# Shorter per-user gather with the overflow rows packed into one shared 128-slot gather per user tile

A Trainium2 kernel in raw Bass, reviewed for correctness before it was run.

## The reference

~~~python
import numpy as np
import jax
import jax.numpy as jnp
def _softmax(x, axis=-1):
    return jax.nn.softmax(x, axis=axis)
def _gelu(x):
    return jax.nn.gelu(x, approximate=True)
def _silu(x):
    return jax.nn.silu(x)
def _sigmoid(x):
    return jax.nn.sigmoid(x)
def _layernorm(x, axis=-1, eps=1e-05):
    m = jnp.mean(x, axis=axis, keepdims=True)
    v = jnp.var(x, axis=axis, keepdims=True)
    return (x - m) / jnp.sqrt(v + eps)
def _scatter_add(tgt, idx, src, axis=0):
    return tgt.at[idx].add(src)
def _segment_sum(src, seg, n):
    return jax.ops.segment_sum(src, seg, n)
kernel_name = 'mk_rec_standalone_d1_rec_r8_a6f00c'
def setup_inputs(seed: int=0):
    np.random.seed(seed)
    _w = jnp.asarray
    def _rec_inputs():
        import jax
        import jax.numpy as jnp
        _rk = jax.random.key(seed)
        r_sequence_ids = jax.random.randint(jax.random.fold_in(_rk, 1), (1024, 200), 35, 109962, jnp.int32)
        return r_sequence_ids
    r_sequence_ids = _rec_inputs()
    def _L0_rec_setup():
        import jax, jax.numpy as jnp
        import numpy as np
        N_ITEMS = 12500
        HIDDEN = 512
        BATCH = 64
        SEQ = 200
        key = jax.random.key(seed)
        k1, k2, k3 = jax.random.split(key, 3)
        sequence_ids = jax.random.randint(k1, (BATCH, SEQ), 0, 13750, dtype=jnp.int64 if jax.config.jax_enable_x64 else jnp.int32)
        emb_table = jax.random.normal(k2, (N_ITEMS, HIDDEN), dtype=jnp.float32) * 0.02
        proj_w = jax.random.normal(k3, (HIDDEN, N_ITEMS), dtype=jnp.float32) * 0.02
        proj_b = jnp.zeros((N_ITEMS,), dtype=jnp.float32)
        return {'sequence_ids': sequence_ids, 'emb_table': emb_table, 'proj_w': proj_w, 'proj_b': proj_b}
    _L0_rec_all = _L0_rec_setup()
    _L0_rec_in = {k: v for k, v in _L0_rec_all.items() if k in ('emb_table', 'proj_w', 'proj_b')}
    del _L0_rec_all
    return {'r_sequence_ids': r_sequence_ids, 'L0_rec_emb_table': _L0_rec_in['emb_table'], 'L0_rec_proj_w': _L0_rec_in['proj_w'], 'L0_rec_proj_b': _L0_rec_in['proj_b']}
def reference(r_sequence_ids, L0_rec_emb_table, L0_rec_proj_w, L0_rec_proj_b):
    import jax
    import jax.numpy as jnp
    def _L0_rec_ref(sequence_ids, emb_table, proj_w, proj_b):
        import jax, jax.numpy as jnp
        import numpy as np
        N_ITEMS = 12500
        HIDDEN = 512
        BATCH = 64
        SEQ = 200
        valid = sequence_ids < emb_table.shape[0]
        safe_ids = jnp.where(valid, sequence_ids, 0)
        seq_emb = emb_table[safe_ids]
        seq_emb = seq_emb * valid[..., None].astype(seq_emb.dtype)
        denom = jnp.maximum(valid.sum(axis=1, keepdims=True).astype(seq_emb.dtype), 1.0)
        user_repr = seq_emb.sum(axis=1) / denom
        logits = user_repr @ proj_w + proj_b
        return logits
    y = _L0_rec_ref(r_sequence_ids, L0_rec_emb_table, L0_rec_proj_w, L0_rec_proj_b)
    return y
_drawn_inputs = setup_inputs
def setup_inputs(seed=0):
    import zlib
    import numpy as np
    out = dict(_drawn_inputs(seed))
    spreads = {'L0_rec_proj_b': (0.0, 0.1)}
    factors = {'L0_rec_emb_table': 2.918, 'L0_rec_proj_w': 2.914}
    for name, (base, spread) in spreads.items():
        noise = np.random.default_rng([zlib.crc32(name.encode()), seed]).standard_normal(out[name].shape)
        drawn = base * np.exp(spread * noise) if base else spread * noise
        out[name] = jnp.asarray(drawn.astype(out[name].dtype))
    for name, factor in factors.items():
        out[name] = (out[name] * factor).astype(out[name].dtype)
    return out
~~~

## The kernel before

This version passed the check below.

~~~python
import concourse.bass as bass
from concourse import mybir
from contextlib import ExitStack
def mean_embedding_projection(nc, ids, table, proj, bias, out, FAST=36,
                              JOIN=(0, 12, 19, 24, 28, 31, 34, 37)):
    F32, F32R = mybir.dt.float32, mybir.dt.float32r
    I32, U32 = mybir.dt.int32, mybir.dt.uint32
    ALU, ACT, AX = mybir.AluOpType, mybir.ActivationFunctionType, mybir.AxisListType
    P = 128
    USERS, SEQ = ids.shape
    ITEMS, HID = table.shape
    TILES = USERS // P
    K = HID // P
    TOP = 8
    BW = 500
    NB = ITEMS // BW
    BACK = 2
    TURNS = TOP // BACK
    LISTED = -(-FAST // TOP) * TOP
    ROUNDS = LISTED // TOP
    RAW, SPLIT, BIAS, ROWS, LISTS, BANKS = 2, 5, 6, 12, 2, 6
    CH = 3
    COLS = FAST * TILES
    GROUP, STAGE = 2, 6
    AGAIN = LISTED - FAST
    MORE = -(-(SEQ - FAST) // TOP)
    KEY_OPS = 4
    SORT_OPS = KEY_OPS + 2 * ROUNDS
    SORT_FIRST, SORT_NEXT = (12, 15, 18, 21, 24), (3, 6, 9, 12, 15)
    SPLIT_FIRST = (2, 5, 8, 11, 14)
    TURN_AHEAD, MEAN_AHEAD, SUM_AHEAD = 2, 5, 6
    assert NB * BW == ITEMS and FAST % ROWS == 0 and ROWS % CH == 0 and STAGE * GROUP * BW >= TILES * SEQ
    assert len(SORT_FIRST) == len(SORT_NEXT) == ROUNDS and len(SPLIT_FIRST) == SPLIT
    start = [max(0, q - (SPLIT - 1)) if t else 0 for t, q in enumerate(JOIN)]
    LOADS = start[-1] + NB
    steps = []
    for q in range(LOADS):
        for t in range(1, TILES):
            if JOIN[t] == q:
                steps += [(x, t, 1) for x in range(start[t], q)]
        here = [t for t in range(TILES) if JOIN[t] <= q < start[t] + NB]
        steps.append((q, here[0], len(here)))
    units = [(q, first + m) for q, first, n in steps for m in range(n)]
    UNITS = len(units)
    assert UNITS == TILES * NB
    first_unit = [min(r for r, (x, _) in enumerate(units) if x == q) for q in range(LOADS)]
    last_unit = [max(r for r, (x, _) in enumerate(units) if x == q) for q in range(LOADS)]
    joined = [min(r for r, (_, x) in enumerate(units) if x == t) for t in range(TILES)]
    stores, at = [], 0
    for q, first, n in steps:
        for m in range(0, n, GROUP):
            stores.append((at + m, q, first + m, min(GROUP, n - m)))
        at += n
    def column_due(c):
        t, j = divmod(c, FAST)
        begin, end = max(0, joined[t - 1] - MEAN_AHEAD + 1), joined[t] - SUM_AHEAD
        return begin + (end - begin) * j // (FAST - 1)
    split_due = [None] * SPLIT + [min(last_unit[q - SPLIT] + 1, first_unit[q] - 1) for q in range(SPLIT, LOADS)]
    w_view = proj.rearrange("(k p) n -> p k n", p=P)
    out_view = out.rearrange("(m p) n -> p m n", p=P)
    ids_view = ids.rearrange("(m p) s -> p m s", p=P)
    bias_view = bias.rearrange("(b n) -> b n", n=BW)
    ctx = ExitStack()
    with ctx:
        def sb(name, shape, dt):
            return ctx.enter_context(nc.sbuf_tensor(name, shape, dt))
        def sem(name):
            return ctx.enter_context(nc.semaphore(name))
        ids_sb = sb("ids_sb", [P, TILES, SEQ], I32)
        shift = sb("shift", [P, SEQ], F32)
        key = sb("key", [P, SEQ], F32)
        top = sb("top", [P, LISTED], F32)
        index = sb("index", [P, LISTS, LISTED], U32)
        count = sb("count", [P, TILES], F32)
        count1 = sb("count1", [P, TILES], F32)
        inv_count = sb("inv_count", [P, TILES], F32)
        limit = sb("limit", [P, MORE], I32)
        over = sb("over", [P, TILES, MORE], F32)
        ones = sb("ones", [P, 1], F32)
        zero = sb("zero", [P, 1], F32)
        hit = sb("hit", [1, TILES, MORE], F32)
        rounds_f = sb("rounds_f", [1, 2 * TILES], F32)
        need = sb("need", [1, 2 * TILES], I32)
        rows = sb("rows", [P, ROWS, HID], F32)
        mean = sb("mean", [P, HID], F32)
        ident = sb("ident", [P, P], F32)
        mean_hi = sb("mean_hi", [P, TILES, K * P], F32R)
        mean_lo = sb("mean_lo", [P, TILES, K * P], F32R)
        fb_key = sb("fb_key", [P, SEQ + AGAIN], F32)
        fb_top = sb("fb_top", [P, TOP], F32)
        fb_index = sb("fb_index", [P, TOP], U32)
        fb_rows = sb("fb_rows", [P, BACK, HID], F32)
        w_raw = sb("w_raw", [P, RAW, K, BW], F32)
        w_hi = sb("w_hi", [P, SPLIT, K, BW], F32R)
        w_lo = sb("w_lo", [P, SPLIT, K, BW], F32R)
        bias_sb = sb("bias_sb", [P, BIAS, BW], F32)
        stage = sb("stage", [P, STAGE, GROUP, BW], F32)
        valid = stage[:].rearrange("p g m n -> p (g m n)")[:, 0:TILES * SEQ].rearrange("p (t s) -> p t s", t=TILES)
        acc = ctx.enter_context(nc.psum_tensor("acc", [P, BANKS, 512], F32))
        turned = ctx.enter_context(nc.psum_tensor("turned", [P, K * P], F32))
        sums = ctx.enter_context(nc.psum_tensor("sums", [P, HID], F32))
        overs = turned[0:1]
        s_ids0 = sem("first_ids_loaded")
        s_ids = sem("ids_loaded")
        s_const = sem("constants_set")
        s_ident = sem("identity_built")
        s_sort = sem("sort_steps")
        s_index = sem("index_ready")
        s_count = sem("count_steps")
        s_overs = sem("overs_summed")
        s_need = sem("needs_ready")
        s_zeroed = sem("groups_zeroed")
        s_rows = [sem(f"rows_gathered{i}") for i in range(ROWS)]
        s_summed = sem("columns_summed")
        s_mean = sem("means_ready")
        s_turned = sem("means_turned")
        s_mean_hi = sem("mean_hi_ready")
        s_mean_lo = sem("mean_lo_ready")
        s_fb = [sem(f"branch_steps{t}") for t in range(TILES)]
        s_fb_go = sem("branch_index_ready")
        s_fb_rows = sem("branch_rows_gathered")
        s_pool_passed = sem("pool_passed")
        s_dve_passed = sem("dve_passed")
        s_raw = [sem(f"w_loaded{i}") for i in range(RAW)]
        s_bias = [sem(f"bias_loaded{i}") for i in range(BIAS)]
        s_w_hi = sem("w_hi_ready")
        s_w_lo = sem("w_lo_ready")
        s_product = sem("products_done")
        s_moved = sem("banks_freed")
        s_stored = [sem(f"stored{i}") for i in range(STAGE)]
        block = ctx.enter_context(nc.Block())
        def further(engine, t):
            return (engine.value_load(need[0:1, t + TILES:t + TILES + 1], min_val=0, max_val=MORE),
                    engine.value_load(need[0:1, t:t + 1], min_val=0, max_val=MORE * TILES))
        @block.sync
        def _(sp):
            def load_w(q):
                if q >= RAW:
                    sp.wait_ge(s_w_lo, q - RAW + 1)
                sp.dma_start(w_raw[:, q % RAW], w_view[:, :, bass.ts(q % NB, BW)]).then_inc(s_raw[q % RAW], 16)
            def load_bias(q):
                if q >= BIAS:
                    sp.wait_ge(s_moved, last_unit[q - BIAS] + 1)
                sp.dma_start(bias_sb[:, q % BIAS],
                             bias_view[q % NB:q % NB + 1].to_broadcast([P, BW])).then_inc(s_bias[q % BIAS], 16)
            def store(g):
                r, q, first, n = stores[g]
                sp.wait_ge(s_moved, r + n)
                sp.dma_start(out_view[:, first:first + n, bass.ts(q % NB, BW)],
                             stage[:, g % STAGE, 0:n]).then_inc(s_stored[g % STAGE], 16)
            sp.dma_start(ids_sb[:, 0], ids_view[:, 0]).then_inc(s_ids0, 16)
            sp.dma_start(ids_sb[:, 1:], ids_view[:, 1:]).then_inc(s_ids, 16)
            for q in range(RAW):
                load_w(q)
            for q in range(BIAS):
                load_bias(q)
            for q in range(RAW, SPLIT + RAW):
                load_w(q)
            for r in range(UNITS):
                for g in range(len(stores)):
                    if stores[g][0] + stores[g][3] - 1 == r:
                        store(g)
                for q in range(SPLIT + RAW, LOADS):
                    if split_due[q - RAW] == r:
                        load_w(q)
                for q in range(BIAS, LOADS):
                    if last_unit[q - BIAS] == r:
                        load_bias(q)
            for i in range(STAGE):
                sp.wait_ge(s_stored[i], 16 * len(range(i, len(stores), STAGE)))
        @block.gpsimd
        def _(pool):
            def alone():
                pool.sem_inc(s_pool_passed, 1)
            pool.memset(ident[:], 0.0).then_inc(s_ident, 1)
            pool.wait_ge(s_ident, 1)
            pool.affine_select(out=ident[:], in_=ident[:], compare_op=ALU.not_equal, fill=1.0, base=0,
                               pattern=[[-1, P]], channel_multiplier=1).then_inc(s_ident, 1)
            pool.iota(limit[:], pattern=[[TOP, MORE]], base=FAST, channel_multiplier=0).then_inc(s_ident, 1)
            def gather(dst, column):
                return pool.indirect_dma_start(
                    out=dst, out_offset=None, in_=table,
                    in_offset=bass.IndirectOffsetOnAxis(ap=column, axis=0),
                    bounds_check=ITEMS - 1, oob_is_err=False)
            for t in range(TILES):
                for j in range(FAST):
                    c = FAST * t + j
                    if j % TOP == 0:
                        pool.wait_ge(s_index, ROUNDS * t + j // TOP + 1)
                    if c % CH == 0:
                        pool.wait_ge(s_zeroed, c // CH + 1)
                        alone()
                    elif j % TOP == 0:
                        alone()
                    gather(rows[:, c % ROWS], index[:, t % LISTS, j:j + 1]).then_inc(s_rows[c % ROWS], 16)
                pool.wait_ge(s_need, 1)
                rounds, rounds_before = further(pool, t)
                with pool.If(rounds > 0):
                    with pool.Fori(0, rounds) as r:
                        for turn in range(TURNS):
                            pool.wait_ge(s_fb_go, TURNS * (rounds_before + r) + (turn + 1))
                            alone()
                            for c in range(BACK):
                                gather(fb_rows[:, c], fb_index[:, BACK * turn + c:BACK * turn + c + 1]).then_inc(
                                    s_fb_rows, 16)
        @block.scalar
        def _(act):
            def clear(g):
                c = CH * g
                if c >= ROWS:
                    act.wait_ge(s_summed, c - ROWS + CH)
                nc.scalar.activation(rows[:, c % ROWS:c % ROWS + CH].rearrange("p c d -> p (c d)"),
                                     zero[:, 0:1].to_broadcast([P, CH * HID]), ACT.Copy).then_inc(s_zeroed, 1)
            def w_high(q):
                if q >= SPLIT:
                    act.wait_ge(s_product, last_unit[q - SPLIT] + 1)
                act.wait_ge(s_raw[q % RAW], 16 * (q // RAW + 1))
                nc.scalar.activation(w_hi[:, q % SPLIT], w_raw[:, q % RAW], ACT.Copy).then_inc(s_w_hi, 1)
            def mean_high(t):
                act.wait_ge(s_turned, t + 1)
                nc.scalar.activation(mean_hi[:, t], turned[:], ACT.Copy).then_inc(s_mean_hi, 1)
            act.wait_ge(s_const, 1)
            ring = ROWS // CH
            for g in range(ring):
                clear(g)
            w_high(0)
            w_high(1)
            for g in range(FAST // CH):
                clear(g + ring)
                if 2 + g < SPLIT:
                    w_high(2 + g)
            mean_high(0)
            for r in range(UNITS):
                for q in range(SPLIT, LOADS):
                    if split_due[q] == r + 1:
                        w_high(q)
                for g in range(FAST // CH, COLS // CH - ring):
                    if column_due(CH * g + CH - 1) == r:
                        clear(g + ring)
                if r + TURN_AHEAD + 1 in joined[1:]:
                    mean_high(joined.index(r + TURN_AHEAD + 1))
        @block.vector
        def _(dve):
            def alone():
                dve.sem_inc(s_dve_passed, 1)
            def keys(dst, t, step, at):
                dve.tensor_scalar(shift[:], ids_sb[:, t], 0.0, float(ITEMS), ALU.is_lt, ALU.mult).then_inc(step, 1)
                dve.wait_ge(step, at + 1)
                dve.tensor_tensor(dst, shift[:], ids_sb[:, t], ALU.add).then_inc(step, 1)
                dve.wait_ge(step, at + 2)
                dve.tensor_scalar(dst, dst, 0.0, -1.0, ALU.max, ALU.mult).then_inc(step, 1)
                dve.wait_ge(step, at + 3)
                dve.tensor_scalar(dst, dst, float(ITEMS), 0.0, ALU.add, ALU.max).then_inc(step, 1)
                dve.wait_ge(step, at + 4)
            def sort(t, r):
                at = SORT_OPS * t
                if r == 0:
                    keys(key[:], t, s_sort, at)
                eight = top[:, TOP * r:TOP * (r + 1)]
                dve.max(eight, key[:]).then_inc(s_sort, 1)
                dve.wait_ge(s_sort, at + KEY_OPS + 2 * r + 1)
                dve.tensor_scalar(index[:, t % LISTS, TOP * r:TOP * (r + 1)], eight, -1.0, float(ITEMS),
                                  ALU.mult, ALU.add).then_inc(s_index, 1)
                dve.match_replace(key[:], eight, key[:], -1.0).then_inc(s_sort, 1)
                dve.wait_ge(s_sort, at + KEY_OPS + 2 * r + 2)
            def add_further(t):
                rounds, rounds_before = further(dve, t)
                with dve.If(rounds > 0):
                    keys(fb_key[:, 0:SEQ], t, s_fb[t], 0)
                    at = KEY_OPS
                    for r in range(ROUNDS):
                        dve.max(fb_top[:], fb_key[:, 0:SEQ]).then_inc(s_fb[t], 1)
                        dve.wait_ge(s_fb[t], at + 2 * r + 1)
                        dve.match_replace(fb_key[:, 0:SEQ], fb_top[:], fb_key[:, 0:SEQ], -1.0).then_inc(s_fb[t], 1)
                        dve.wait_ge(s_fb[t], at + 2 * r + 2)
                    at += 2 * ROUNDS + 1
                    dve.tensor_copy(fb_key[:, SEQ:], fb_top[:, TOP - AGAIN:]).then_inc(s_fb[t], 1)
                    dve.wait_ge(s_fb[t], at)
                    per_round = 2 * TURNS + 2
                    with dve.Fori(0, rounds) as r:
                        step = per_round * r + at
                        dve.max(fb_top[:], fb_key[:]).then_inc(s_fb[t], 1)
                        dve.wait_ge(s_fb[t], step + 1)
                        alone()
                        dve.match_replace(fb_key[:], fb_top[:], fb_key[:], -1.0).then_inc(s_fb[t], 1)
                        dve.tensor_scalar(fb_index[:], fb_top[:], -1.0, float(ITEMS), ALU.mult, ALU.add)
                        for turn in range(TURNS):
                            dve.memset(fb_rows[:], 0.0).then_inc(s_fb_go, 1)
                            done = TURNS * (rounds_before + r) + (turn + 1)
                            dve.wait_ge(s_fb_rows, 16 * BACK * done)
                            for c in range(BACK):
                                dve.tensor_tensor(sums[:], sums[:], fb_rows[:, c], ALU.add).then_inc(s_fb[t], 1)
                                dve.wait_ge(s_fb[t], step + (2 + BACK * turn + c + 1))
                            alone()
            def add_column(c):
                t, j = divmod(c, FAST)
                dve.wait_ge(s_rows[c % ROWS], 16 * (c // ROWS + 1))
                if j == 0:
                    if t:
                        dve.wait_ge(s_mean, t)
                    dve.tensor_copy(sums[:], rows[:, c % ROWS]).then_inc(s_summed, 1)
                else:
                    dve.wait_ge(s_summed, c)
                    dve.tensor_tensor(sums[:], sums[:], rows[:, c % ROWS], ALU.add).then_inc(s_summed, 1)
            def mean_of(t):
                dve.wait_ge(s_summed, FAST * (t + 1))
                add_further(t)
                if t:
                    dve.wait_ge(s_turned, t)
                dve.tensor_scalar(mean[:], sums[:], inv_count[:, t:t + 1], None, ALU.mult).then_inc(s_mean, 1)
            def mean_low(t):
                dve.wait_ge(s_mean_hi, t + 1)
                dve.tensor_tensor(mean_lo[:, t], turned[:], mean_hi[:, t].bitcast(F32), ALU.subtract).then_inc(
                    s_mean_lo, 1)
            def w_low(q):
                dve.wait_ge(s_w_hi, q + 1)
                dve.tensor_tensor(w_lo[:, q % SPLIT], w_raw[:, q % RAW], w_hi[:, q % SPLIT].bitcast(F32),
                                  ALU.subtract).then_inc(s_w_lo, 1)
            def move_out(r):
                q, _ = units[r]
                g = max(x for x in range(len(stores)) if stores[x][0] <= r)
                if r == first_unit[q]:
                    dve.wait_ge(s_bias[q % BIAS], 16 * (q // BIAS + 1))
                if r == stores[g][0] and g >= STAGE:
                    dve.wait_ge(s_stored[g % STAGE], 16 * (g // STAGE))
                dve.wait_ge(s_product, r + 1)
                dve.tensor_tensor(stage[:, g % STAGE, r - stores[g][0]], acc[:, r % BANKS, 0:BW],
                                  bias_sb[:, q % BIAS], ALU.add).then_inc(s_moved, 1)
            dve.memset(zero[:], 0.0).then_inc(s_const, 1)
            dve.memset(ones[:], 1.0).then_inc(s_const, 1)
            dve.wait_ge(s_ids0, 16)
            for r in range(ROUNDS):
                sort(0, r)
            dve.wait_ge(s_ids, 16)
            dve.tensor_scalar(valid, ids_sb[:], float(ITEMS), None, ALU.is_lt).then_inc(s_count, 1)
            dve.wait_ge(s_count, 1)
            dve.tensor_reduce(count[:], valid, AX.X, ALU.add).then_inc(s_count, 1)
            dve.wait_ge(s_count, 2)
            dve.wait_ge(s_ident, 3)
            dve.tensor_tensor(over[:], count[:].rearrange("p (t o) -> p t o", o=1).to_broadcast([P, TILES, MORE]),
                              limit[:].rearrange("p (o r) -> p o r", o=1).to_broadcast([P, TILES, MORE]),
                              ALU.is_gt).then_inc(s_count, 1)
            dve.tensor_scalar(count1[:], count[:], 1.0, None, ALU.max).then_inc(s_count, 1)
            dve.wait_ge(s_count, 4)
            dve.reciprocal(inv_count[:], count1[:]).then_inc(s_count, 1)
            for c in range(FAST):
                add_column(c)
                if c == 3:
                    dve.wait_ge(s_count, 5)
                    dve.wait_ge(s_overs, 1)
                    dve.tensor_scalar(hit[:].rearrange("o t r -> o (t r)"), overs[0:1, 0:TILES * MORE], 1.0, None,
                                      ALU.min).then_inc(s_count, 1)
                    dve.wait_ge(s_count, 6)
                    dve.memset(rounds_f[:, 0:1], 0.0)
                    for t in range(1, TILES):
                        dve.tensor_reduce(rounds_f[:, t:t + 1], hit[:, 0:t].rearrange("o t r -> o (t r)"), AX.X, ALU.add)
                    dve.tensor_reduce(rounds_f[:, TILES:], hit[:], AX.X, ALU.add).then_inc(s_count, 1)
                    dve.wait_ge(s_count, 7)
                    dve.tensor_copy(need[:], rounds_f[:]).then_inc(s_need, 1)
                    dve.wait_ge(s_need, 1)
                if c in SPLIT_FIRST:
                    w_low(SPLIT_FIRST.index(c))
                if c in SORT_FIRST:
                    sort(1, SORT_FIRST.index(c))
            mean_of(0)
            mean_low(0)
            for r in range(UNITS):
                move_out(r)
                for q in range(SPLIT, LOADS):
                    if split_due[q] == r:
                        w_low(q)
                for c in range(FAST, COLS):
                    if column_due(c) == r:
                        add_column(c)
                        t, j = divmod(c, FAST)
                        if j in SORT_NEXT and t + 1 < TILES:
                            sort(t + 1, SORT_NEXT.index(j))
                if r + MEAN_AHEAD in joined[1:]:
                    mean_of(joined.index(r + MEAN_AHEAD))
                if r + TURN_AHEAD + 1 in joined[1:]:
                    mean_low(joined.index(r + TURN_AHEAD + 1))
        @block.tensor
        def _(pe):
            def turn(t):
                pe.wait_ge(s_mean, t + 1)
                if t:
                    pe.wait_ge(s_mean_lo, t)
                for k in range(K):
                    last = nc.tensor.transpose(turned[:, k * P:(k + 1) * P], mean[:, k * P:(k + 1) * P], ident[:])
                last.then_inc(s_turned, 1)
            pe.wait_ge(s_count, 3)
            pe.wait_ge(s_const, 2)
            nc.tensor.matmul(overs[0:1, 0:TILES * MORE], ones[:], over[:].rearrange("p t r -> p (t r)"),
                             start=True, stop=True).then_inc(s_overs, 1)
            pe.wait_ge(s_ident, 2)
            pe.wait_ge(s_need, 1)
            turn(0)
            for r in range(UNITS):
                q, t = units[r]
                if r + TURN_AHEAD in joined[1:]:
                    turn(joined.index(r + TURN_AHEAD))
                if r == joined[t]:
                    pe.wait_ge(s_mean_lo, t + 1)
                if r == first_unit[q]:
                    pe.wait_ge(s_w_lo, q + 1)
                if r >= BANKS:
                    pe.wait_ge(s_moved, r - BANKS + 1)
                bank = acc[:, r % BANKS, 0:BW]
                for k in range(K):
                    hi, lo = (x[:, t, k * P:(k + 1) * P] for x in (mean_hi, mean_lo))
                    high, low = (x[:, q % SPLIT, k] for x in (w_hi, w_lo))
                    nc.tensor.matmul(bank, hi, high, start=k == 0, stop=False)
                    nc.tensor.matmul(bank, hi, low, start=False, stop=False)
                    last = nc.tensor.matmul(bank, lo, high, start=False, stop=k == K - 1)
                last.then_inc(s_product, 1)
_INS = ["r_sequence_ids", "L0_rec_emb_table", "L0_rec_proj_w", "L0_rec_proj_b"]
def kernel(**inputs):
    import numpy as _np
    import concourse.bacc as _bacc
    from concourse import mybir as _mybir
    from concourse.bass_utils import run_bass_kernel_spmd as _run
    nc = _bacc.Bacc("TRN2", target_bir_lowering=False, num_devices=1)
    arrays, args = {}, []
    for name in _INS:
        a = _np.ascontiguousarray(inputs[name])
        arrays[f"in_{name}_dram"] = a
        args.append(nc.dram_tensor(f"in_{name}_dram", a.shape, _mybir.dt.from_np(a.dtype), kind="ExternalInput").ap())
    shape = (arrays["in_r_sequence_ids_dram"].shape[0], arrays["in_L0_rec_proj_w_dram"].shape[1])
    args.append(nc.dram_tensor("out_0_dram", shape, _mybir.dt.float32, kind="ExternalOutput").ap())
    mean_embedding_projection(nc, *args)
    r = _run(nc, [arrays], core_ids=[0])
    return r.results[0]["out_0_dram"]
~~~

## The change

The kernel averages the embeddings of each user's valid ids and projects the means. This version cuts the per-user gather columns from 36 to 26. Ids ranked 26 to 39 go into 128 shared slots per user tile: prefix sums on TensorE assign the slots, a one-hot matrix lists them, one indirect gather fetches their rows, and a matmul adds those rows back to their users. A tile whose overflow exceeds 128 slots, or that has a user with more than 40 valid ids, keeps the old fallback loop. The projection schedule is retimed so that tiles join earlier.

~~~diff
--- before.py
+++ after.py
@@ -1,10 +1,10 @@
 import concourse.bass as bass
 from concourse import mybir
 from contextlib import ExitStack
-def mean_embedding_projection(nc, ids, table, proj, bias, out, FAST=36,
-                              JOIN=(0, 12, 19, 24, 28, 31, 34, 37)):
-    F32, F32R = mybir.dt.float32, mybir.dt.float32r
+def mean_embedding_projection(nc, ids, table, proj, bias, out, FAST=26,
+                              JOIN=(0, 11, 16, 20, 23, 25, 27, 29)):
+    F32, F32R, BF16 = mybir.dt.float32, mybir.dt.float32r, mybir.dt.bfloat16
     I32, U32 = mybir.dt.int32, mybir.dt.uint32
     ALU, ACT, AX = mybir.AluOpType, mybir.ActivationFunctionType, mybir.AxisListType
     P = 128
     USERS, SEQ = ids.shape
@@ -15,23 +15,27 @@
     BW = 500
     NB = ITEMS // BW
     BACK = 2
     TURNS = TOP // BACK
+    ROUNDS = 5
+    SORTED = ROUNDS * TOP
+    REST = SORTED - FAST
+    REST_AT = 18
     LISTED = -(-FAST // TOP) * TOP
-    ROUNDS = LISTED // TOP
-    RAW, SPLIT, BIAS, ROWS, LISTS, BANKS = 2, 5, 6, 12, 2, 6
-    CH = 3
+    RAW, SPLIT, BIAS, ROWS, LISTS, BANKS = 2, 5, 4, 12, 2, 6
+    CH = 2
     COLS = FAST * TILES
     GROUP, STAGE = 2, 6
     AGAIN = LISTED - FAST
     MORE = -(-(SEQ - FAST) // TOP)
     KEY_OPS = 4
     SORT_OPS = KEY_OPS + 2 * ROUNDS
-    SORT_FIRST, SORT_NEXT = (12, 15, 18, 21, 24), (3, 6, 9, 12, 15)
-    SPLIT_FIRST = (2, 5, 8, 11, 14)
-    TURN_AHEAD, MEAN_AHEAD, SUM_AHEAD = 2, 5, 6
-    assert NB * BW == ITEMS and FAST % ROWS == 0 and ROWS % CH == 0 and STAGE * GROUP * BW >= TILES * SEQ
-    assert len(SORT_FIRST) == len(SORT_NEXT) == ROUNDS and len(SPLIT_FIRST) == SPLIT
+    SORT_NEXT, SELECT_NEXT, LIST_NEXT, SLOTS_NEXT = (1, 3, 5, 7, 9), 11, 16, 21
+    SPLIT_FIRST = (0, 2, 4, 7, 10)
+    TURN_AHEAD, MEAN_AHEAD, REST_AHEAD, SUM_AHEAD = 2, 4, 5, 6
+    VALUES, PLACE, TOTALS, BEFORE = P, P + REST, 2 * P, 2 * P + 2 * TILES
+    assert NB * BW == ITEMS and FAST % CH == 0 and ROWS % CH == 0 and STAGE * GROUP * BW >= TILES * SEQ
+    assert len(SORT_NEXT) == ROUNDS and len(SPLIT_FIRST) == SPLIT and PLACE < TOTALS
     start = [max(0, q - (SPLIT - 1)) if t else 0 for t, q in enumerate(JOIN)]
     LOADS = start[-1] + NB
     steps = []
     for q in range(LOADS):
@@ -68,10 +72,10 @@
             return ctx.enter_context(nc.semaphore(name))
         ids_sb = sb("ids_sb", [P, TILES, SEQ], I32)
         shift = sb("shift", [P, SEQ], F32)
         key = sb("key", [P, SEQ], F32)
-        top = sb("top", [P, LISTED], F32)
-        index = sb("index", [P, LISTS, LISTED], U32)
+        top = sb("top", [P, SORTED], F32)
+        index = sb("index", [P, LISTS, SORTED], U32)
         count = sb("count", [P, TILES], F32)
         count1 = sb("count1", [P, TILES], F32)
         inv_count = sb("inv_count", [P, TILES], F32)
         limit = sb("limit", [P, MORE], I32)
@@ -80,8 +84,29 @@
         zero = sb("zero", [P, 1], F32)
         hit = sb("hit", [1, TILES, MORE], F32)
         rounds_f = sb("rounds_f", [1, 2 * TILES], F32)
         need = sb("need", [1, 2 * TILES], I32)
+        many = sb("many", [P, 2 * TILES], BF16)
+        fits = sb("fits", [P, TILES], F32)
+        misses = sb("misses", [P, TILES], F32)
+        rest = sb("rest", [P, TILES], BF16)
+        before = sb("before", [P, TILES], F32)
+        through = sb("through", [P, TILES], F32)
+        ones_b = sb("ones_b", [P, P], BF16)
+        earlier = sb("earlier", [P, P], BF16)
+        slot_row = sb("slot_row", [P, P], I32)
+        slot_col = sb("slot_col", [P, 1], I32)
+        slots = sb("slots", [P, P], F32)
+        own_slot = sb("own_slot", [P, 1], F32)
+        below = sb("below", [P, P], F32)
+        select = sb("select", [P, P], F32)
+        placed = sb("placed", [P, LISTS, P], F32)
+        rank = sb("rank", [P, 1], F32)
+        chosen = sb("chosen", [P, REST], F32)
+        value = sb("value", [P, 1], F32)
+        rest_index = sb("rest_index", [P, LISTS], U32)
+        rest_rows = sb("rest_rows", [P, HID], F32)
+        rest_mean = sb("rest_mean", [P, HID], F32)
         rows = sb("rows", [P, ROWS, HID], F32)
         mean = sb("mean", [P, HID], F32)
         ident = sb("ident", [P, P], F32)
         mean_hi = sb("mean_hi", [P, TILES, K * P], F32R)
@@ -105,8 +130,19 @@
         s_const = sem("constants_set")
         s_ident = sem("identity_built")
         s_sort = sem("sort_steps")
         s_index = sem("index_ready")
+        s_totals = sem("totals_summed")
+        s_before = sem("places_summed")
+        s_select = sem("select_steps")
+        s_listed = sem("rests_listed")
+        s_placed = sem("places_ready")
+        s_slot = sem("slot_steps")
+        s_rest_index = sem("rest_index_ready")
+        s_rest_zeroed = sem("rest_rows_zeroed")
+        s_rest_rows = sem("rest_rows_gathered")
+        s_rest = sem("rests_summed")
+        s_rest_mean = sem("rest_means_ready")
         s_count = sem("count_steps")
         s_overs = sem("overs_summed")
         s_need = sem("needs_ready")
         s_zeroed = sem("groups_zeroed")
@@ -176,16 +212,27 @@
             pool.wait_ge(s_ident, 1)
             pool.affine_select(out=ident[:], in_=ident[:], compare_op=ALU.not_equal, fill=1.0, base=0,
                                pattern=[[-1, P]], channel_multiplier=1).then_inc(s_ident, 1)
             pool.iota(limit[:], pattern=[[TOP, MORE]], base=FAST, channel_multiplier=0).then_inc(s_ident, 1)
+            pool.iota(slot_row[:], pattern=[[1, P]], base=0, channel_multiplier=0).then_inc(s_ident, 1)
+            pool.iota(slot_col[:], pattern=[[1, 1]], base=0, channel_multiplier=1).then_inc(s_ident, 1)
+            pool.memset(ones_b[:], 1.0).then_inc(s_ident, 1)
+            pool.wait_ge(s_ident, 6)
+            pool.affine_select(out=earlier[:], in_=ones_b[:], compare_op=ALU.is_ge, fill=0.0, base=-1,
+                               pattern=[[1, P]], channel_multiplier=-1).then_inc(s_ident, 1)
             def gather(dst, column):
                 return pool.indirect_dma_start(
                     out=dst, out_offset=None, in_=table,
                     in_offset=bass.IndirectOffsetOnAxis(ap=column, axis=0),
                     bounds_check=ITEMS - 1, oob_is_err=False)
             for t in range(TILES):
                 for j in range(FAST):
                     c = FAST * t + j
+                    if j == REST_AT:
+                        pool.wait_ge(s_rest_index, t + 1)
+                        pool.wait_ge(s_rest_zeroed, t + 1)
+                        alone()
+                        gather(rest_rows[:], rest_index[:, t % LISTS:t % LISTS + 1]).then_inc(s_rest_rows, 16)
                     if j % TOP == 0:
                         pool.wait_ge(s_index, ROUNDS * t + j // TOP + 1)
                     if c % CH == 0:
                         pool.wait_ge(s_zeroed, c // CH + 1)
@@ -218,23 +265,47 @@
                 nc.scalar.activation(w_hi[:, q % SPLIT], w_raw[:, q % RAW], ACT.Copy).then_inc(s_w_hi, 1)
             def mean_high(t):
                 act.wait_ge(s_turned, t + 1)
                 nc.scalar.activation(mean_hi[:, t], turned[:], ACT.Copy).then_inc(s_mean_hi, 1)
+            def clear_rest(t):
+                if t:
+                    act.wait_ge(s_rest, t)
+                nc.scalar.activation(rest_rows[:], zero[:, 0:1].to_broadcast([P, HID]), ACT.Copy).then_inc(s_rest_zeroed, 1)
+            def place(t):
+                act.wait_ge(s_listed, t + 1)
+                nc.scalar.activation(placed[:, t % LISTS], turned[:, 0:P], ACT.Copy).then_inc(s_placed, 1)
+            def rest_share(t):
+                act.wait_ge(s_rest, t + 1)
+                nc.scalar.activation(rest_mean[:], turned[:], ACT.Copy,
+                                     scale=inv_count[:, t:t + 1]).then_inc(s_rest_mean, 1)
             act.wait_ge(s_const, 1)
             ring = ROWS // CH
             for g in range(ring):
                 clear(g)
+            clear_rest(0)
             w_high(0)
+            place(0)
             w_high(1)
             for g in range(FAST // CH):
                 clear(g + ring)
-                if 2 + g < SPLIT:
-                    w_high(2 + g)
+                if 1 <= g < SPLIT - 1:
+                    w_high(1 + g)
+            place(1)
+            rest_share(0)
+            clear_rest(1)
             mean_high(0)
             for r in range(UNITS):
                 for q in range(SPLIT, LOADS):
                     if split_due[q] == r + 1:
                         w_high(q)
+                for t in range(1, TILES - 1):
+                    if column_due(FAST * t + LIST_NEXT) + 1 == r:
+                        place(t + 1)
+                if r + REST_AHEAD + 1 in joined[1:]:
+                    t = joined.index(r + REST_AHEAD + 1)
+                    rest_share(t)
+                    if t + 1 < TILES:
+                        clear_rest(t + 1)
                 for g in range(FAST // CH, COLS // CH - ring):
                     if column_due(CH * g + CH - 1) == r:
                         clear(g + ring)
                 if r + TURN_AHEAD + 1 in joined[1:]:
@@ -267,14 +338,14 @@
                 rounds, rounds_before = further(dve, t)
                 with dve.If(rounds > 0):
                     keys(fb_key[:, 0:SEQ], t, s_fb[t], 0)
                     at = KEY_OPS
-                    for r in range(ROUNDS):
+                    for r in range(LISTED // TOP):
                         dve.max(fb_top[:], fb_key[:, 0:SEQ]).then_inc(s_fb[t], 1)
                         dve.wait_ge(s_fb[t], at + 2 * r + 1)
                         dve.match_replace(fb_key[:, 0:SEQ], fb_top[:], fb_key[:, 0:SEQ], -1.0).then_inc(s_fb[t], 1)
                         dve.wait_ge(s_fb[t], at + 2 * r + 2)
-                    at += 2 * ROUNDS + 1
+                    at += 2 * (LISTED // TOP) + 1
                     dve.tensor_copy(fb_key[:, SEQ:], fb_top[:, TOP - AGAIN:]).then_inc(s_fb[t], 1)
                     dve.wait_ge(s_fb[t], at)
                     per_round = 2 * TURNS + 2
                     with dve.Fori(0, rounds) as r:
@@ -301,14 +372,34 @@
                     dve.tensor_copy(sums[:], rows[:, c % ROWS]).then_inc(s_summed, 1)
                 else:
                     dve.wait_ge(s_summed, c)
                     dve.tensor_tensor(sums[:], sums[:], rows[:, c % ROWS], ALU.add).then_inc(s_summed, 1)
+            def choose(t):
+                if t:
+                    dve.wait_ge(s_listed, t)
+                dve.tensor_scalar(below[:], slots[:], through[:, t:t + 1], None, ALU.is_lt).then_inc(s_select, 1)
+                dve.wait_ge(s_select, 2 * t + 1)
+                dve.scalar_tensor_tensor(select[:], slots[:], before[:, t:t + 1], below[:], ALU.is_ge,
+                                         ALU.mult).then_inc(s_select, 1)
+            def fill_slots(t):
+                dve.wait_ge(s_listed, t + 1)
+                dve.tensor_scalar(rank[:], turned[:, PLACE:PLACE + 1], -1.0, own_slot[:], ALU.mult, ALU.add).then_inc(s_slot, 1)
+                dve.wait_ge(s_slot, 3 * t + 1)
+                dve.scalar_tensor_tensor(chosen[:], slots[:, 0:REST], rank[:], turned[:, VALUES:VALUES + REST],
+                                         ALU.is_equal, ALU.mult).then_inc(s_slot, 1)
+                dve.wait_ge(s_slot, 3 * t + 2)
+                dve.tensor_reduce(value[:], chosen[:], AX.X, ALU.add).then_inc(s_slot, 1)
+                dve.wait_ge(s_slot, 3 * t + 3)
+                dve.tensor_scalar(rest_index[:, t % LISTS:t % LISTS + 1], value[:], -1.0, float(ITEMS),
+                                  ALU.mult, ALU.add).then_inc(s_rest_index, 1)
             def mean_of(t):
                 dve.wait_ge(s_summed, FAST * (t + 1))
                 add_further(t)
                 if t:
                     dve.wait_ge(s_turned, t)
-                dve.tensor_scalar(mean[:], sums[:], inv_count[:, t:t + 1], None, ALU.mult).then_inc(s_mean, 1)
+                dve.wait_ge(s_rest_mean, t + 1)
+                dve.scalar_tensor_tensor(mean[:], sums[:], inv_count[:, t:t + 1], rest_mean[:], ALU.mult,
+                                         ALU.add).then_inc(s_mean, 1)
             def mean_low(t):
                 dve.wait_ge(s_mean_hi, t + 1)
                 dve.tensor_tensor(mean_lo[:, t], turned[:], mean_hi[:, t].bitcast(F32), ALU.subtract).then_inc(
                     s_mean_lo, 1)
@@ -335,34 +426,57 @@
             dve.tensor_scalar(valid, ids_sb[:], float(ITEMS), None, ALU.is_lt).then_inc(s_count, 1)
             dve.wait_ge(s_count, 1)
             dve.tensor_reduce(count[:], valid, AX.X, ALU.add).then_inc(s_count, 1)
             dve.wait_ge(s_count, 2)
-            dve.wait_ge(s_ident, 3)
+            dve.tensor_scalar(many[:, 0:TILES], count[:], -float(FAST), 0.0, ALU.add, ALU.max).then_inc(s_count, 1)
+            dve.tensor_scalar(many[:, TILES:], count[:], float(SORTED), None, ALU.is_gt).then_inc(s_count, 1)
+            dve.tensor_scalar(count1[:], count[:], 1.0, None, ALU.max).then_inc(s_count, 1)
+            dve.wait_ge(s_ident, 7)
             dve.tensor_tensor(over[:], count[:].rearrange("p (t o) -> p t o", o=1).to_broadcast([P, TILES, MORE]),
                               limit[:].rearrange("p (o r) -> p o r", o=1).to_broadcast([P, TILES, MORE]),
                               ALU.is_gt).then_inc(s_count, 1)
-            dve.tensor_scalar(count1[:], count[:], 1.0, None, ALU.max).then_inc(s_count, 1)
-            dve.wait_ge(s_count, 4)
+            dve.tensor_copy(slots[:], slot_row[:])
+            dve.tensor_copy(own_slot[:], slot_col[:])
+            dve.wait_ge(s_count, 5)
             dve.reciprocal(inv_count[:], count1[:]).then_inc(s_count, 1)
+            dve.wait_ge(s_totals, 1)
+            dve.tensor_scalar(misses[:], turned[:, TOTALS + TILES:TOTALS + 2 * TILES], 0.5, None, ALU.is_lt).then_inc(s_count, 1)
+            dve.wait_ge(s_count, 8)
+            dve.scalar_tensor_tensor(fits[:], turned[:, TOTALS:TOTALS + TILES], P + 0.5, misses[:], ALU.is_lt,
+                                     ALU.mult).then_inc(s_count, 1)
+            dve.wait_ge(s_count, 9)
+            dve.tensor_tensor(rest[:], many[:, 0:TILES], fits[:], ALU.mult).then_inc(s_count, 1)
+            dve.tensor_scalar(misses[:], fits[:], -1.0, 1.0, ALU.mult, ALU.add).then_inc(s_count, 1)
+            dve.wait_ge(s_overs, 1)
+            dve.tensor_scalar(hit[:].rearrange("o t r -> o (t r)"), overs[0:1, 0:TILES * MORE], 1.0, None,
+                              ALU.min).then_inc(s_count, 1)
+            dve.wait_ge(s_before, 1)
+            dve.tensor_copy(before[:], turned[:, BEFORE:BEFORE + TILES]).then_inc(s_count, 1)
+            dve.wait_ge(s_count, 13)
+            dve.tensor_tensor(through[:], before[:], rest[:], ALU.add).then_inc(s_count, 1)
+            dve.wait_ge(s_count, 14)
+            choose(0)
+            dve.tensor_tensor(hit[:], hit[:], misses[0:1].rearrange("o (t r) -> o t r", r=1).to_broadcast([1, TILES, MORE]),
+                              ALU.mult).then_inc(s_count, 1)
+            fill_slots(0)
             for c in range(FAST):
                 add_column(c)
-                if c == 3:
-                    dve.wait_ge(s_count, 5)
-                    dve.wait_ge(s_overs, 1)
-                    dve.tensor_scalar(hit[:].rearrange("o t r -> o (t r)"), overs[0:1, 0:TILES * MORE], 1.0, None,
-                                      ALU.min).then_inc(s_count, 1)
-                    dve.wait_ge(s_count, 6)
+                if c in SPLIT_FIRST:
+                    w_low(SPLIT_FIRST.index(c))
+                if c == 1:
+                    dve.wait_ge(s_count, 15)
                     dve.memset(rounds_f[:, 0:1], 0.0)
                     for t in range(1, TILES):
                         dve.tensor_reduce(rounds_f[:, t:t + 1], hit[:, 0:t].rearrange("o t r -> o (t r)"), AX.X, ALU.add)
                     dve.tensor_reduce(rounds_f[:, TILES:], hit[:], AX.X, ALU.add).then_inc(s_count, 1)
-                    dve.wait_ge(s_count, 7)
+                    dve.wait_ge(s_count, 16)
                     dve.tensor_copy(need[:], rounds_f[:]).then_inc(s_need, 1)
                     dve.wait_ge(s_need, 1)
-                if c in SPLIT_FIRST:
-                    w_low(SPLIT_FIRST.index(c))
-                if c in SORT_FIRST:
-                    sort(1, SORT_FIRST.index(c))
+                if c - 8 in SORT_NEXT:
+                    sort(1, SORT_NEXT.index(c - 8))
+                if c == SLOTS_NEXT:
+                    choose(1)
+            fill_slots(1)
             mean_of(0)
             mean_low(0)
             for r in range(UNITS):
                 move_out(r)
@@ -372,10 +486,15 @@
                 for c in range(FAST, COLS):
                     if column_due(c) == r:
                         add_column(c)
                         t, j = divmod(c, FAST)
-                        if j in SORT_NEXT and t + 1 < TILES:
-                            sort(t + 1, SORT_NEXT.index(j))
+                        if t + 1 < TILES:
+                            if j in SORT_NEXT:
+                                sort(t + 1, SORT_NEXT.index(j))
+                            if j == SELECT_NEXT:
+                                choose(t + 1)
+                            if j == SLOTS_NEXT:
+                                fill_slots(t + 1)
                 if r + MEAN_AHEAD in joined[1:]:
                     mean_of(joined.index(r + MEAN_AHEAD))
                 if r + TURN_AHEAD + 1 in joined[1:]:
                     mean_low(joined.index(r + TURN_AHEAD + 1))
@@ -387,17 +506,46 @@
                     pe.wait_ge(s_mean_lo, t)
                 for k in range(K):
                     last = nc.tensor.transpose(turned[:, k * P:(k + 1) * P], mean[:, k * P:(k + 1) * P], ident[:])
                 last.then_inc(s_turned, 1)
-            pe.wait_ge(s_count, 3)
+            def list_rest(t):
+                pe.wait_ge(s_select, 2 * t + 2)
+                if t == 1:
+                    pe.wait_ge(s_placed, t)
+                    pe.wait_ge(s_rest_index, t)
+                if t > 1:
+                    pe.wait_ge(s_mean_lo, t - 1)
+                nc.tensor.transpose(turned[:, 0:P], select[:], ident[:])
+                nc.tensor.matmul(turned[:, VALUES:VALUES + REST], select[:], top[:, FAST:SORTED], start=True, stop=True)
+                nc.tensor.matmul(turned[:, PLACE:PLACE + 1], select[:], before[:, t:t + 1],
+                                 start=True, stop=True).then_inc(s_listed, 1)
+            def sum_rest(t):
+                pe.wait_ge(s_rest_rows, 16 * (t + 1))
+                pe.wait_ge(s_placed, min(t + 2, TILES))
+                pe.wait_ge(s_rest_index, min(t + 2, TILES))
+                if t + 1 == TILES:
+                    pe.wait_ge(s_mean_lo, t)
+                nc.tensor.matmul(turned[:], placed[:, t % LISTS], rest_rows[:], start=True, stop=True).then_inc(s_rest, 1)
+            pe.wait_ge(s_count, 6)
             pe.wait_ge(s_const, 2)
+            pe.wait_ge(s_ident, 7)
+            nc.tensor.matmul(turned[:, TOTALS:TOTALS + 2 * TILES], ones_b[:], many[:], start=True, stop=True).then_inc(s_totals, 1)
             nc.tensor.matmul(overs[0:1, 0:TILES * MORE], ones[:], over[:].rearrange("p t r -> p (t r)"),
                              start=True, stop=True).then_inc(s_overs, 1)
-            pe.wait_ge(s_ident, 2)
-            pe.wait_ge(s_need, 1)
+            pe.wait_ge(s_count, 10)
+            nc.tensor.matmul(turned[:, BEFORE:BEFORE + TILES], earlier[:], rest[:], start=True, stop=True).then_inc(s_before, 1)
+            pe.wait_ge(s_count, 14)
+            list_rest(0)
+            list_rest(1)
+            sum_rest(0)
             turn(0)
             for r in range(UNITS):
                 q, t = units[r]
+                for x in range(1, TILES - 1):
+                    if column_due(FAST * x + LIST_NEXT) + 1 == r:
+                        list_rest(x + 1)
+                if r + REST_AHEAD in joined[1:]:
+                    sum_rest(joined.index(r + REST_AHEAD))
                 if r + TURN_AHEAD in joined[1:]:
                     turn(joined.index(r + TURN_AHEAD))
                 if r == joined[t]:
                     pe.wait_ge(s_mean_lo, t + 1)
~~~

## The check

The check is the build for the chip, then a run in the instruction-level simulator with its race detector on. The run must end, and the outputs must be finite and agree with the reference within bounds. The ways it can end:

A. it passes
B. a data race: two accesses to the same memory (SBUF, PSUM or DRAM) that nothing orders, a PSUM bank conflict among them
C. a semaphore race: a wait that different increments can meet, or an increment or clear that is not ordered with a wait and can change what the wait sees
D. deadlock or hang: instructions wait on each other for ever, whether the build finds the cycle, the simulator stops, or the run times out
E. NaN or inf turns up in an output or on the way
F. wrong values: finite, but they differ from the reference by more than the check allows
G. a read of memory that was never written or still holds another tile's data, or an access out of bounds
H. the build refuses the kernel: no space, an operand or instruction that the hardware rules do not allow, or a check of the builder such as low-precision accumulation
I. the chip stops the program with an error

## The review, before the run

**PSUM bank `turned` (highest risk).** The 512 fp32 columns of `turned` are exactly one bank. It now holds `overs` (0–175), the transposed selection (0–127), VALUES (128–141), PLACE (142), TOTALS (256–271) and BEFORE (272–279). The columns are kept apart where needed, but the bank is shared. The old code strictly alternated engines on it. Three places now do not.

1. PE issues the totals matmul with `.then_inc(s_totals, 1)`, and the `overs` matmul follows with no wait. DVE passes `dve.wait_ge(s_totals, 1)` and reads `turned[:, TOTALS + TILES:...]` for `misses`, then TOTALS again for `fits`. It waits for `s_overs` only later. The `overs` write (partition 0, 176 fp32 columns, `start=True`) is therefore unordered with two DVE reads of the same bank and quadrant.
2. PE starts the `earlier` matmul into BEFORE at `pe.wait_ge(s_count, 10)`. DVE's read of `overs[0:1, ...]` into `hit` is increment 12, so it is unordered with that write.
3. After `s_listed`, ACT `place(t)` reads `turned[:, 0:P]` while DVE `fill_slots(t)` reads PLACE and VALUES. These are two readers of one bank, in every tile.

The Trainium skill's PSUM page says that two engines on one bank and 32-partition quadrant collide even at disjoint columns, reads against reads included. It also says a `start=True` matmul clears written-bits over the whole bank in the quadrants it writes. Byte-disjointness closes none of these. Site 1 also overlaps in time: DVE has only short work left before its read, while the fp32 `overs` matmul follows the tiny bf16 totals one directly.

**Rest of the `turned` protocol.** `list_rest(1)` waits for `s_placed` and `s_rest_index`. Later lists wait for `s_mean_lo >= t-1`. `sum_rest` waits for the next tile's place and index, and the last tile waits for `s_mean_lo`. `turn` waits for `s_mean`, which follows `s_rest_mean`. All safe.

**`s_count`.** valid 1, count 2, many 3–4, count1 5, over 6, reciprocal 7, misses 8, fits 9, rest 10, misses 11, hit 12, before 13, through 14, hit 15, rounds 16. Every wait matches.

**Other counts.** `SORT_OPS` is 14, matching 4+10. `s_index` gains 5 per tile and Pool waits for at most 5t+4. `s_slot` gains 3 and `s_select` 2 per tile.

**Buffer reuse.**
- `top`: `fill_slots(t)` waits for `s_listed` before `sort(t+1)` overwrites it.
- `select`: `choose(t)` waits for `s_listed >= t`.
- `placed`: `list_rest(t)` follows `sum_rest(t-2)` on PE.
- `rest_rows`: cleared after `s_rest >= t`, and one gather is in flight at a time.
- `rest_index`: reused only after `mean_of` has waited for `s_rest_mean`.
- `rest_mean`: `sum_rest(t)` follows `turn(t-1)`, which waited for `s_mean`.

**Deadlock.** `joined` is [0, 11, 25, 41, 57, 71, 85, 101]. For tile 1, columns end at unit 5, `list_rest(2)` is at 4, `sum_rest(1)` at 6, `mean_of(1)` at 7 and `turn(1)` at 9. ACT waits at 5 for PE at 6, which needs earlier DVE, ACT and Pool work. The prelude `w_high`/`w_low` order also closes. `BIAS = 4` still spans the four catch-up blocks. No cycle found.

**Space and operands.** SBUF comes to about 211.3 kB per partition against about 212,800 bytes, so it is tight but fits. Each DVE instruction takes at most one PSUM tensor. bf16 carries only integers up to 174, all exact.

**Values.** `earlier[p, j]` is 1 for j > p, an exclusive prefix. An unowned slot gives value 0 and index 12500, which the bounds check skips over a zeroed row. Expected overflow is about 77 of 128 slots. With FAST=26, AGAIN=6 re-appends ranks 26–31 correctly in the fallback.

**Least trust:** the totals and `overs` matmuls issued back to back while DVE reads the first one's result from the same bank.

A 28%, B 58%, C 2%, D 3%, E 1%, F 2%, G 1%, H 4%, I 1%

Forecast: B.

## The result

The version failed with a data race.

~~~text
PsumBankConflict: PSUM bank conflict (core 0): DVE READ(turned) and the earlier PE WRITE(turned) both use PSUM bank 6, partitions 0-31, and nothing orders them: the earlier instruction is PE instruction #2 and engine DVE is only synchronized with PE instructions through #1. Two engines may not access one 2048-byte PSUM bank within the same 32-partition quadrant at the same time, reads included and whether or not their bytes overlap (here partitions 0-0 on PE and 0-127 on DVE): the bank is one single-ported RAM per partition and the hardware does not arbitrate. On trn2 the NEFF runs to completion and NRT reports TRAINIUM_NC_ERROR_TYPE_PSUM_COLLISION (NRT_EXEC_COMPLETED_WITH_ERR, code 1004), a colliding read can return corrupted data and a colliding Activation or DVE write is mostly dropped; measured for every pairing of a PE write, an Activation read or write and a DVE read or write in one block, clean across quadrants and across banks. Order the two with a semaphore wait, or put them on different banks. (neuron-cc's scheduler fences such pairs, in a pass concourse does not run; Tile serializes the accesses to each PSUM bank.)
Prior Instruction I-5220 :  PE Matmult out=[dt.float32@turned_set:[[512, 1], [1, 176]]] in=[dt.float32@over_set:[[176, 128], [1, 176]], dt.float32@ones_set:[[1, 128], [1, 1]]] start_tensor_calc=True stop_tensor_calc=True tile_size=(128, 32) tile_position=(0, 0)  update:S[overs_summed]++1
Current Instruction I-2494 : DVE TensorScalarPtr wait:S[totals_summed]>=1 out=[dt.float32@misses_set:[[8, 128], [1, 8]]] in=[dt.float32@turned_set+264:[[512, 128], [1, 8]], 0.5] op0=AluOpType.is_lt reverse0=False op1=AluOpType.bypass reverse1=False apply_transpose=False is_tensor_scalar_addr=False is_scalar_tensor_tensor=False is_tensor_tensor_scan=False negate_second_output=False  update:S[count_steps]++1
~~~

## The repair

A later version passed the same check. Against the failing version:

~~~diff
--- before.py
+++ after.py
@@ -124,7 +124,7 @@
         acc = ctx.enter_context(nc.psum_tensor("acc", [P, BANKS, 512], F32))
         turned = ctx.enter_context(nc.psum_tensor("turned", [P, K * P], F32))
         sums = ctx.enter_context(nc.psum_tensor("sums", [P, HID], F32))
-        overs = turned[0:1]
+        overs = sums[0:1]
         s_ids0 = sem("first_ids_loaded")
         s_ids = sem("ids_loaded")
         s_const = sem("constants_set")
@@ -271,7 +271,7 @@
                     act.wait_ge(s_rest, t)
                 nc.scalar.activation(rest_rows[:], zero[:, 0:1].to_broadcast([P, HID]), ACT.Copy).then_inc(s_rest_zeroed, 1)
             def place(t):
-                act.wait_ge(s_listed, t + 1)
+                act.wait_ge(s_rest_index, t + 1)
                 nc.scalar.activation(placed[:, t % LISTS], turned[:, 0:P], ACT.Copy).then_inc(s_placed, 1)
             def rest_share(t):
                 act.wait_ge(s_rest, t + 1)
@@ -283,8 +283,8 @@
                 clear(g)
             clear_rest(0)
             w_high(0)
+            w_high(1)
             place(0)
-            w_high(1)
             for g in range(FAST // CH):
                 clear(g + ring)
                 if 1 <= g < SPLIT - 1:
@@ -298,7 +298,7 @@
                     if split_due[q] == r + 1:
                         w_high(q)
                 for t in range(1, TILES - 1):
-                    if column_due(FAST * t + LIST_NEXT) + 1 == r:
+                    if column_due(FAST * t + SLOTS_NEXT) + 1 == r:
                         place(t + 1)
                 if r + REST_AHEAD + 1 in joined[1:]:
                     t = joined.index(r + REST_AHEAD + 1)
~~~

## Which parts matter

Each of these was run through the same check:

- the repair without its part at lines 286 to 287 (from `place(0)`) of the failing version: passed the check
- the repair without its part at lines 301 to 301 (from `if column_due(FAST * t + LIST_NEXT) + 1 == r:`) of the failing version: passed the check
- only the part of the repair at lines 127 to 127 (from `overs = turned[0:1]`) of the failing version: failed with a data race ("PsumBankConflict: PSUM bank conflict (core 0): Activation READ(turned) and the earlier DVE READ(turned) both use PSUM bank 6, partitions 0-31, and nothing orders them: the earlier instruction is DVE instruction #41 and engine Activation is only synchronized with DVE instructions through #39. Two engines may not access one 2048-byte PSUM bank within the same 32-partition quadrant at the same time, reads included and whether or not their bytes overlap (here partitions 0-127 on DVE and 0-127 on Activation): the bank is one single-ported RAM per partition an")
- the repair without its part at lines 274 to 274 (from `act.wait_ge(s_listed, t + 1)`) of the failing version: failed with a data race ("PsumBankConflict: PSUM bank conflict (core 0): Activation READ(turned) and the earlier DVE READ(turned) both use PSUM bank 6, partitions 0-31, and nothing orders them: the earlier instruction is DVE instruction #41 and engine Activation is only synchronized with DVE instructions through #39. Two engines may not access one 2048-byte PSUM bank within the same 32-partition quadrant at the same time, reads included and whether or not their bytes overlap (here partitions 0-127 on DVE and 0-127 on Activation): the bank is one single-ported RAM per partition an")
- only the part of the repair at lines 274 to 274 (from `act.wait_ge(s_listed, t + 1)`) of the failing version: failed with a data race, as before
- only the part of the repair at lines 286 to 287 (from `place(0)`) of the failing version: failed with a data race, as before

## Why

**The fault.** `overs = turned[0:1]` puts the overflow counts in the same PSUM bank as the new slot results. `turned` is 512 fp32 columns, exactly one 2048-byte bank. PE issues two matmuls into it in a row:
- the totals matmul, ending in `.then_inc(s_totals, 1)`
- the `overs` matmul, ending in `.then_inc(s_overs, 1)`

They are the first and second matmuls in the PE block. DVE then runs `dve.wait_ge(s_totals, 1)` and computes `misses` from `turned[:, TOTALS + TILES:TOTALS + 2 * TILES]`. That starts at column 256 + 8 = 264, the `turned_set+264` of the message.

The wait orders DVE behind PE #1 only. PE #2 writes columns 0–175 on partition 0, and DVE reads columns 264–271 on partitions 0–127. Both touch quadrant 0–31 of bank 6. `dve.wait_ge(s_overs, 1)` comes later in the DVE stream, after `misses` and `fits` have read the bank. The bytes are disjoint, but the bank is shared.

**A second conflict.** With only the `overs` move applied, the check fails on an Activation read against DVE #41, with Activation ordered only through DVE #39. Counting DVE compute instructions in code order:
- 2 memsets and 19 instructions for `sort(0, r)`: 21
- `valid` 22, `count` 23, `many` 24–25, `count1` 26, `over` 27, slot copies 28–29, reciprocal 30
- `misses` 31, `fits` 32, `rest` 33, `misses` 34, `hit` 35, `before` 36, `through` 37
- `below` 38, `select` 39, the second `hit` 40
- `rank` in `fill_slots(0)` 41

So the read of `turned[:, 0:P]` by `place(0)` is unordered with the read of `turned[:, PLACE:PLACE + 1]` by `rank`. Both were released by `s_listed`. Activation's order comes through `s_select` to PE and then `s_listed`, which reaches `select` (#39) and no further.

**What the repair does.** `overs = sums[0:1]` moves the counts to another bank. PE writes `sums` only there. DVE reads it behind `s_overs` and later overwrites it in its own stream with `add_column(0)`, after `dve.wait_ge(s_count, 13)`. This also removes another unordered pair in the code: the `hit` read (increment 12) against the `earlier` matmul, which starts at `s_count` 10. No run reported that pair.

`act.wait_ge(s_rest_index, t + 1)` holds `place(t)` until the last instruction of `fill_slots(t)`. That instruction follows `rank` and `chosen` through the `s_slot` waits, so both DVE reads of the bank are over. Both lines cure the conflicts, by separation and by order; neither merely quiets the check.

**What did not decide it.** Swapping `place(0)` with `w_high(1)`, and moving later `place` calls from `LIST_NEXT` to `SLOTS_NEXT`, only change where Activation meets its new wait. With one of them left out, whichever it was, the repair still passed.

**What the runs decide.** The repair without the `place` wait failed with the same message as the `overs` move alone, and the `place` wait alone failed with a data race. The repair without the `overs` move alone was not run, but its other parts only change Activation's order and cannot order PE #2 against the DVE reads, so both lines are needed in this repair. The two together without either rescheduling part were not run. Waiting for `s_overs` before `misses`, instead of moving `overs`, was not run and would leave the `hit` pair unordered.

## On a chip

Yes, whenever the accesses overlap in time: the Trainium skill's PSUM page reports that a PE write against a VectorE read, and a ScalarE read against a VectorE read, on one bank and quadrant raise `PSUM_COLLISION` (status 1004) and mostly return wrong data to the colliding reader, at disjoint columns too, though with fewer wrong elements for smaller reads. A corrupted `misses` value could wrongly keep a user's overflow out of the shared slots or let it in, and a corrupted `rank` value could list the wrong id for a slot. Whether these instructions would actually overlap on a chip is not shown.

## The review in hindsight

The forecast was right, and its first site is the one reported. The deciding step was "PE issues the totals matmul with `.then_inc(s_totals, 1)`, and the `overs` matmul follows with no wait", combined with judging order by bank and quadrant instead of by columns. Its third site, `place(t)` against `fill_slots(t)`, is the conflict that appears once `overs` has moved; DVE #41 counts out to `rank` in tile 0. Its second site, `hit` against the `earlier` matmul, was never reported by a run, though the `overs` move removes it too.

One real flaw is the weight. The review stated that "Byte-disjointness closes none of these" and found no semaphore for any of the three sites, yet left 28% on a pass. The PSUM page states the rule without exception for these engine pairs, so the code already supported more than 58%. The remark that site 1 "also overlaps in time" was an estimate without a timing, and the argument did not need it: the message objects to missing order.

## What to carry to other kernels

When a change packs several small results into one PSUM bank, list every access by bank and 32-partition quadrant and find the semaphore between each pair on different engines, reads against reads included. A semaphore on one matmul does not order the next matmul into that bank. When one semaphore releases two engines that both read the bank in the same quadrant, one must wait for the other or its data must move to another bank or quadrant. After closing the first conflict, keep looking: here a second one stood behind it, and both repairs were needed.
